# A change to a kernel

A Trainium2 kernel in raw Bass. Each change is traced through the code before it is run; then its result is given, and at the end why.

## The inputs

From the reference program:

~~~python
kernel_name = 'mk_gnn_preln_d1_gnn_r8_5a9f36'
_drawn_inputs = setup_inputs
def setup_inputs(seed: int=0):
    np.random.seed(seed)
    _w = jnp.asarray
    def _rec_inputs():
        import jax
        import jax.numpy as jnp
        _gk = jax.random.key(seed)
        x = -0.000202 + 1 * jax.random.normal(jax.random.fold_in(_gk, 1), (6250, 64), jnp.float32)
        src = jax.random.randint(jax.random.fold_in(_gk, 2), (200000,), 0, 6250, jnp.int32)
        dst = jax.random.randint(jax.random.fold_in(_gk, 3), (200000,), 0, 6250, jnp.int32)
        _o = jnp.argsort(dst, stable=True)
        src = src[_o]
        dst = dst[_o]
        return (x, src, dst)
    x, src, dst = _rec_inputs()
    def _L0_gnn_setup():
        import jax, jax.numpy as jnp
        import numpy as np
        N_NODES = 12500
        N_EDGES = 200000
        D = 64
        def _ngcf_conv(x, W1, W2, src, dst, n_nodes):
            ones = jnp.ones(src.shape[0], dtype=x.dtype)
            deg_out = jnp.clip(jax.ops.segment_sum(ones, src, num_segments=n_nodes), 1.0)
            deg_in = jnp.clip(jax.ops.segment_sum(ones, dst, num_segments=n_nodes), 1.0)
            norm = jax.lax.rsqrt(deg_out[src] * deg_in[dst])
            h_src = x[src]
            h_dst = x[dst]
            msg = (h_src @ W1 + h_src * h_dst @ W2) * norm[:, None]
            agg = jax.ops.segment_sum(msg, dst, num_segments=n_nodes)
            return x @ W1 + agg
        key = jax.random.key(seed)
        ks = jax.random.split(key, 8)
        s = 1.0 / np.sqrt(D)
        return {'x': jax.random.normal(ks[0], (N_NODES, D), dtype=jnp.float32), 'edge_src': jax.random.randint(ks[1], (N_EDGES,), 0, N_NODES, dtype=jnp.int32), 'edge_dst': jax.random.randint(ks[2], (N_EDGES,), 0, N_NODES, dtype=jnp.int32), 'W1_1': jax.random.normal(ks[3], (D, D), dtype=jnp.float32) * s, 'W2_1': jax.random.normal(ks[4], (D, D), dtype=jnp.float32) * s, 'W1_2': jax.random.normal(ks[5], (D, D), dtype=jnp.float32) * s, 'W2_2': jax.random.normal(ks[6], (D, D), dtype=jnp.float32) * s}
    _L0_gnn_all = _L0_gnn_setup()
    _L0_gnn_in = {k: v for k, v in _L0_gnn_all.items() if k in ('W1_1', 'W2_1', 'W1_2', 'W2_2')}
    del _L0_gnn_all
    return {'x': x, 'src': src, 'dst': dst, 'L0_gnn_W1_1': _L0_gnn_in['W1_1'], 'L0_gnn_W2_1': _L0_gnn_in['W2_1'], 'L0_gnn_W1_2': _L0_gnn_in['W1_2'], 'L0_gnn_W2_2': _L0_gnn_in['W2_2']}
def setup_inputs(seed=0):
    import zlib
    import numpy as np
    out = dict(_drawn_inputs(seed))
    spreads = {}
    factors = {}
    for name, (base, spread) in spreads.items():
        noise = np.random.default_rng([zlib.crc32(name.encode()), seed]).standard_normal(out[name].shape)
        drawn = base * np.exp(spread * noise) if base else spread * noise
        out[name] = jnp.asarray(drawn.astype(out[name].dtype))
    for name, factor in factors.items():
        out[name] = (out[name] * factor).astype(out[name].dtype)
    return out
~~~

## The kernel

This version passes the check below. Parts that the changes do not touch are left out, as marked.

~~~python
from contextlib import ExitStack
import concourse.bass as bass
from concourse import mybir
from concourse.alu_op_type import AluOpType as ALU
FP32 = mybir.dt.float32
# ... lines 6 to 11 stand in the diff
U16 = mybir.dt.uint16
ACT = mybir.ActivationFunctionType
AX = mybir.AxisListType
NODES, D, EDGES = 6250, 64, 200000
P, Q = 125, 50
BLOCKS = 49
WORDS = 16
PERWORD = 8
GROUPS = BLOCKS * WORDS
TILES, ROWS = 7, 112
PER_TILE = BLOCKS // TILES
SPAN = 384
STEPS = SPAN // 128
BSTEPS = WORDS * STEPS
GRAIN = 16
ROWLEN = 1600
# ... lines 28 to 43 stand in the diff
KEYLEN = GROUPS * STEPS * 2
STACKLEN = 2 * PER_TILE * SPAN
MID = 24
# ... lines 47 to 51 left out
class Chain:
    def __init__(self, eng, sem):
        self.eng, self.sem, self.n = eng, sem, 0
    def __call__(self, ins):
        self.n += 1
        ins.then_inc(self.sem, 1)
# ... lines 58 to 61 left out
def node_rows(dram, s, b0, b1):
    rows = 32
    if b1 == BLOCKS and b0 == BLOCKS - 1:
        rows = len(range(128 * b0 + s, NODES, 4))
# ... lines 66 to 76 left out
def fast_path(nc, c, x, src, dst, weights, out, flag):
    def sb(name, shape, dt):
        return c.enter_context(nc.sbuf_tensor(name, shape, dt))
    def ps(name, shape, dt=FP32):
        return c.enter_context(nc.psum_tensor(name, shape, dt))
    def sem(name):
        return c.enter_context(nc.semaphore(name))
# ... lines 84 to 86 left out
    dst_main = dst.rearrange("(p c) -> p c", p=SROWS)
    words = sb("words", [128, BLOCKS, Q, WORDS], U16)
# ... lines 89 to 108 stand in the diff
    group0 = sb("group0", [ROWS, TILES], FP32)
    offset = sb("offset", [ROWS, TILES], FP32)
    before = sb("before", [ROWS, TILES], FP32)
    begin = sb("begin", [ROWS, TILES], FP32)
    begin_i = sb("begin_i", [ROWS, TILES], U32)
    ident = sb("ident", [128, 128], FP32)
    identb = sb("identb", [128, 128], BF16)
# ... lines 116 to 126 stand in the diff
    rstd = sb("rstd", [128, BLOCKS], FP32)
    bound = sb("bound", [128, 1], FP32)
# ... lines 129 to 142 left out
    fine = []
# ... lines 144 to 148 left out
    los_flat = los[:].rearrange("p a s c -> p (a s c)")
    los_1, los_2 = los_flat[:, BSTEPS * 128:2 * BSTEPS * 128], los_flat[:, 2 * BSTEPS * 128:]
    dst_i = los_2[0:SROWS, 0:2 * ROWLEN].bitcast(I32)
    later = los_2[0:SROWS, 2 * ROWLEN:2 * ROWLEN + GROUPS]
    first = los_2[0:SROWS, 2 * ROWLEN + GROUPS:2 * ROWLEN + 3 * GROUPS].bitcast(FP32)
    window = los_1[0:ROWS, 0:2 * TILES * SAMPLES].bitcast(I32).rearrange("p (t e) -> p t e", t=TILES)
# ... lines 155 to 175 stand in the diff
    g1 = [work_f[:, (4 + i) * D:(5 + i) * D] for i in range(2)]
    pair = [work_f[:, (6 + 2 * i) * D:(8 + 2 * i) * D].rearrange("p (k f) -> p k f", k=2) for i in range(2)]
    pair_t = [work_f[:, (10 + 2 * i) * D:(12 + 2 * i) * D] for i in range(2)]
    slab = [ps(f"slab{i}", [128, 512]) for i in range(2)]
    diff = [ps(f"diff{i}", [128, 2, 512]) for i in range(2)]
    turn_t = ps("turn_t", [128, 512])
    iota_bank = ps("iota_bank", [128, 512])
    bound_ps = turn_t[:, 3 * 128:3 * 128 + D]
# ... lines 184 to 191 left out
    consts = sem("consts")
# ... lines 193 to 196 left out
    x_in = sem("x_in")
    later_ready = sem("later_ready")
    rows_counted = sem("rows_counted")
    row_ready = sem("row_ready")
    window_in = [sem(f"window_in{i}") for i in range(2)]
# ... lines 202 to 222 stand in the diff
    act_steps = sem("act_steps")
    wabs_ready = sem("wabs_ready")
# ... lines 225 to 233 stand in the diff
    hi0_ready = sem("hi0_ready")
    parts0_ready = sem("parts0_ready")
# ... lines 236 to 249 left out
    totals_ready = sem("totals_ready")
    totals_summed = sem("totals_summed")
# ... lines 252 to 266 stand in the diff
    def pairs_of(u):
        return (STEPS * (u + 1) + 1) // 2
# ... lines 269 to 271 left out
    with nc.Block() as block:
        @block.sync
        def _(sp):
            def load_x():
                sp.wait_ge(x_zeroed, 1)
                for s in range(4):
                    for b0, b1 in ((0, BLOCKS - 1), (BLOCKS - 1, BLOCKS)):
                        part, n = node_rows(x, s, b0, b1)
                        sp.dma_start(x_sb[32 * s:32 * s + n, b0:b1], part).then_inc(x_in, 16)
# ... lines 281 to 299 left out
            for b0, b1 in STORES:
                sp.wait_ge(y_ready, b1)
                for s in range(4):
                    part, n = node_rows(out, s, b0, b1)
                    sp.dma_start(part, x_sb[32 * s:32 * s + n, b0:b1]).then_inc(y_out, 16)
# ... lines 305 to 307 left out
        def _(pool):
            nc.gpsimd.iota(first, [[PERWORD, GROUPS]], base=0, channel_multiplier=0,
                           allow_small_or_imprecise_dtypes=True).then_inc(consts, 1)
            nc.gpsimd.iota(group0[:], [[PERWORD * ROWS, TILES]], base=0, channel_multiplier=PERWORD,
                           allow_small_or_imprecise_dtypes=True).then_inc(consts, 1)
            nc.gpsimd.iota(iota_p[:], [[1, 4], [4, 32]], base=0, channel_multiplier=0,
                           allow_small_or_imprecise_dtypes=True).then_inc(consts, 1)
            nc.gpsimd.iota(of_v[:, 1], [[1, Q - 1]], base=-MID, channel_multiplier=0,
                           allow_small_or_imprecise_dtypes=True).then_inc(consts, 1)
            nc.gpsimd.iota(part_i[:], [[0, 1]], base=0, channel_multiplier=1).then_inc(consts, 1)
            nc.gpsimd.iota(word_no[:], [[1, WORDS]], base=0, channel_multiplier=0,
                           allow_small_or_imprecise_dtypes=True).then_inc(consts, 1)
            nc.gpsimd.memset(identb[:], 0.0).then_inc(consts, 1)
            nc.gpsimd.memset(ident[:], 0.0).then_inc(consts, 1)
# ... lines 322 to 330 stand in the diff
                nc.gpsimd.indirect_dma_start(
                    out=window[:, t, :], out_offset=None, in_=stab,
                    in_offset=bass.IndirectOffsetOnAxis(ap=row_i[:, t:t + 1], axis=0)).then_inc(
                        window_in[min(t, 1)], 16)
            def fetch(t, k):
# ... lines 336 to 358 stand in the diff
                fetch(0, k)
            for t in range(1, TILES):
                find_window(t)
# ... lines 362 to 388 stand in the diff
            v(nc.vector.tensor_copy(iota_pairs, iota_p[:].bitcast(FP32)))
            v(nc.vector.tensor_scalar(part_i[:], part_i[:], 31, None, ALU.bitwise_and))
# ... lines 391 to 396 left out
            nc.vector.tensor_tensor(out=select[:].rearrange("p (w v) -> p w v", w=WORDS),
                                    in0=of_v[:, 2].unsqueeze(1).to_broadcast([96, WORDS, Q - 1]),
                                    in1=mask[:].unsqueeze(2).to_broadcast([96, WORDS, Q - 1]),
                                    op=ALU.mult).then_inc(select_ready, 1)
            dve.wait_ge(dst_in, 32)
# ... lines 402 to 408 stand in the diff
            def find_begin(t0, t1):
                dve.wait_ge(window_in[min(t0, 1)], 16 * (t1 - t0))
                for t in range(t0, t1):
                    v(nc.vector.tensor_scalar(junk[:, t], window[:, t], group0[:, t:t + 1], None,
                                              ALU.is_lt, ALU.add, accum_out=before[:, t:t + 1]))
                v(nc.vector.scalar_tensor_tensor(begin[:, t0:t1], row_f[:, t0:t1], float(SAMPLES), before[:, t0:t1],
# ... lines 415 to 478 stand in the diff
            def second_scale():
                dve.wait_ge(bound_ready, 1)
                v(nc.vector.tensor_reduce(out=bound[:], in_=bound_ps, axis=AX.X, op=ALU.max))
                v(nc.vector.tensor_scalar(bound[:], bound[:], 2.0 ** -60, None, ALU.max))
                v(nc.vector.tensor_scalar(power[:].bitcast(I32), bound[:].bitcast(I32), 0x7F800000, None,
                                          ALU.bitwise_and))
                v(nc.vector.tensor_scalar(scale1[:].bitcast(I32), power[:].bitcast(I32), -1.0, float(254 << 23),
                                          ALU.mult, ALU.add))
                v(nc.vector.tensor_scalar(scale1[:], scale1[:], 2.0 ** 14, None, ALU.mult))
                v(nc.vector.tensor_scalar(unscale1[:], power[:], 2.0 ** -14 / UNIT, None, ALU.mult))
            def unpack(n):
# ... lines 490 to 493 left out
                for s in range(4):
                    to = tile_words[:, n % 2, :, 8 * s:8 * s + 8]
                    if s == 0:
                        ins = nc.vector.tensor_scalar(to, packed, 0x03030303, None, ALU.bitwise_and)
                    else:
                        ins = nc.vector.tensor_scalar(to, packed, 2 * s, 0x03030303, ALU.logical_shift_right,
# ... lines 500 to 539 stand in the diff
                                        in1=rdo_sc0[:, qs].unsqueeze(2).to_broadcast([128, PIECE, D]),
                                        op=ALU.mult).then_inc(scaled_ready, 1)
            def low_piece(i):
                qs = slice(i * PIECE, (i + 1) * PIECE)
                dve.wait_ge(hi0_ready, i + 1)
                nc.vector.tensor_tensor(out=parts0[:, qs, D:2 * D], in0=scaled[:, qs], in1=parts0[:, qs, 0:D],
                                        op=ALU.subtract).then_inc(parts0_ready, 1)
# ... lines 547 to 553 left out
            def sums(n):
# ... lines 555 to 561 left out
                nc.vector.scalar_tensor_tensor(s_sum[a], acc[a][:, D:2 * D], unscale, s_hi[a],
                                               ALU.mult, ALU.add).then_inc(s_ready, 1)
# ... lines 564 to 590 left out
            for n in range(POSITIONS + 1):
                if n > 0:
                    finish(n - 1)
                if n == BLOCKS:
                    dve.wait_ge(root_ready, BLOCKS)
                    nc.vector.tensor_reduce(out=totals[:, 1:2], in_=deg_in[:], axis=AX.X,
                                            op=ALU.add).then_inc(totals_ready, 1)
# ... lines 598 to 608 left out
        def _(pe):
            pe.wait_ge(later_ready, 1)
            for t in range(TILES):
                ins = nc.tensor.matmul(row_ps[0:ROWS, t:t + 1], later[:, t * ROWS:(t + 1) * ROWS], onesb[0:SROWS],
                                       start=True, stop=True)
            ins.then_inc(rows_counted, 1)
            def turn(t):
                pe.wait_ge(p_saved, t + 1)
                if t:
                    pe.wait_ge(keys_ready, t)
                for j in range(STEPS):
                    ins = nc.tensor.matmul(turn_t[:, j * ROWS:(j + 1) * ROWS], p_rows[:, j * 128:(j + 1) * 128],
                                           identb[0:ROWS, 0:ROWS], start=True, stop=True)
                ins.then_inc(turned, 1)
            def weigh_hots(m):
                if m >= 2:
                    pe.wait_ge(weights_ready, m - 1)
                for bank, (u, k) in enumerate(slots(m)):
                    i, t, j = u % 2, u // UPT, u // 2 % PER_TILE
                    if i == 0 and k == 0:
                        pe.wait_ge(stack_in[t % 2][j], 48 * (t // 2 + 1))
                    ins = nc.tensor.matmul(diff[m % 2][:, bank, 0:HALF],
                                           stack[0:80, t % 2, j, k * 128:(k + 1) * 128],
                                           select[0:80, i * HALF:(i + 1) * HALF], start=True, stop=True)
                ins.then_inc(diff_ready, 1)
            def products(u):
                for m in pairs_beside(u):
# ... lines 636 to 654 stand in the diff
                weigh_hots(m)
            for u in range(UNITS):
# ... lines 657 to 663 stand in the diff
            pe.wait_ge(slab_saved, UNITS)
# ... lines 665 to 671 left out
            def weigh(n):
                a = n % 2
                pe.wait_ge(t_saved, n + 1)
                if n >= 2:
                    if n - 2 < BLOCKS:
                        pe.wait_ge(z_used, n - 1)
                    else:
                        pe.wait_ge(y_ready, n - 1 - BLOCKS)
                        pe.wait_ge(z_used, BLOCKS)
                nc.tensor.matmul(turn_z[a][:, 0:D], pair_t[a], wt[:, n // BLOCKS], start=True,
                                 stop=True).then_inc(z_ready, 1)
            for n in range(POSITIONS):
# ... lines 684 to 690 left out
                for q in range(BLOCKS):
                    if n == 0 and q % PIECE == 0:
                        pe.wait_ge(parts0_ready, q // PIECE + 1)
                    if n == BLOCKS and q == BLOCKS - 1:
                        pe.wait_ge(parts1_ready, BLOCKS)
                    ins = nc.tensor.matmul(acc[a][:, 0:width], tiles[:, a, q], parts[:, q, 0:width],
# ... lines 697 to 705 left out
                ins.then_inc(acc_ready, 1)
            turn_pair(POSITIONS - 1)
            weigh(POSITIONS - 1)
# ... lines 709 to 723 stand in the diff
                nc.scalar.activation(to, turn_t[:, 0:STEPS * ROWS].rearrange("e (j i) -> e j i", j=STEPS)
                                     .unsqueeze(3).to_broadcast([128, STEPS, ROWS, 2]), ACT.Copy).then_inc(keys_ready, 1)
            def save_weights(m):
                act.wait_ge(diff_ready, m + 1)
# ... lines 728 to 749 stand in the diff
                for m in pairs_beside(u):
                    save_weights(m)
                if u in SAVE_AFTER:
# ... lines 753 to 761 stand in the diff
            act.wait_ge(deg_ready, 1)
            nc.scalar.activation(rdo[:], rdo[:], ACT.Sqrt).then_inc(deg_rooted, 1)
            for i in range(BLOCKS // PIECE):
                qs = slice(i * PIECE, (i + 1) * PIECE)
                act.wait_ge(scaled_ready, i + 1)
                nc.scalar.activation(parts0[:, qs, 0:D], scaled[:, qs], ACT.Copy).then_inc(hi0_ready, 1)
            def save_t(n):
# ... lines 769 to 771 left out
                nc.scalar.activation(pair_t[n % 2], t_ps[n % 2][:, 0:128], ACT.Copy).then_inc(t_saved, 1)
            for n in range(POSITIONS + 1):
                if n:
                    save_t(n - 1)
                    if n - 1 < BLOCKS:
                        act.wait_ge(g1_ready, n)
                        nc.scalar.activation(parts1[:, n - 1, 0:D], g1[(n - 1) % 2], ACT.Copy).then_inc(hi1_ready, 1)
                        nc.scalar.activation(h[:, n - 1], turn_z[(n - 1) % 2][:, 0:D], ACT.Relu,
                                             scale=rdi[:, n - 1:n]).then_inc(z_used, 1)
# ... lines 781 to 791 left out
def general_start(nc, c, x, src, dst, weights, out):
    kit = Kit()
    def sb(name, shape, dt, c=c):
        return c.enter_context(nc.sbuf_tensor(name, shape, dt))
    def ps(name, shape, c=c, dt=FP32):
        return c.enter_context(nc.psum_tensor(name, shape, dt))
    def sem(name, c=c):
        return c.enter_context(nc.semaphore(name))
    kit.sb, kit.ps, kit.sem = sb, ps, sem
# ... lines 801 to 811 left out
    with ExitStack() as c1:
        sq = sb("e_sq", [P, Q, D], FP32, c1)
        mean = sb("e_mean", [P, Q], FP32, c1)
        var = sb("e_var", [P, Q], FP32, c1)
        loaded = sem("e_loaded", c1)
        steps = sem("e_steps", c1)
        squared = sem("e_squared", c1)
        var_ready = sem("e_var_ready", c1)
        std_ready = sem("e_std_ready", c1)
# ... lines 821 to 861 left out
def general_path(nc, kit):
    x_v, out_v, src, dst = kit.x_v, kit.out_v, kit.src, kit.dst
    sb, ps, sem, tally = kit.sb, kit.ps, kit.sem, kit.tally
    ident, ones, wt, h, rdo, rdi = kit.ident, kit.ones, kit.wt, kit.h, kit.rdo, kit.rdi
    TILES = EDGES // P
# ... lines 867 to 884 left out
        rows = sb("e_rows", [P, D], FP32, c)
# ... lines 886 to 916 left out
                added = sem(name + "added", c1)
# ... lines 918 to 993 left out
        turned = sem("e_turned", c)
# ... lines 995 to 998 left out
        h_ready = sem("e_h_ready", c)
        for n, (to, r) in enumerate(((src, rdo), (dst, rdi))):
# ... lines 1001 to 1092 left out
~~~

## The check

Each version is built for the chip and then run in the instruction-level simulator with its race detector on. The run must end, and the outputs must be finite and agree with the reference within bounds. A version can fail by a data race, a semaphore race, a deadlock, NaN or inf, wrong values, a read of memory that it has not written, or a refusal by the build. The simulator fills memory that was never written with NaN and refuses most reads of bytes that still belong to an earlier tile.

## Change 1, to the kernel above

~~~diff
--- before.py
+++ after.py
@@ -6,6 +6,7 @@
 BF16 = mybir.dt.bfloat16
 FP16 = mybir.dt.float16
 FP8 = mybir.dt.float8e4
+FP8E5 = mybir.dt.float8e5
 I32 = mybir.dt.int32
 U32 = mybir.dt.uint32
 I16 = mybir.dt.int16
@@ -28,16 +29,20 @@
 SROWS = EDGES // ROWLEN
 SAMPLES = ROWLEN // GRAIN
 LASTBEGIN = (EDGES - SPAN) // GRAIN
-QW = 50
-LOS_RING = 6
+LOS_RING = 3
 HOT_RING = 4
+SAVED_RING = 3
 EARLY_TILES = 4
 EPS = 1e-5
 UNIT = 2.0 ** -9
+EDGE_UNIT = 2.0 ** -13
+BOTH = 1.0 + 0x3C / 1024.0
+MAGIC = 2.0 ** 23
 SC0 = 2.0 ** 12
 PITCH = 130
 PIECE = 7
 HALF = 8 * (Q - 1)
+COLS = HALF + Q - 1
 UNITS = 2 * BLOCKS
 USTEPS = BSTEPS // 2
 UPT = 2 * PER_TILE
@@ -89,20 +94,20 @@
     x_sb = sb("x_sb", [128, BLOCKS, D], FP32)
     h = sb("h", [128, BLOCKS, D], FP32)
     late = sb("late", [128, BLOCKS * PITCH], FP16)
-    los = sb("los", [128, LOS_RING, USTEPS, 128], BF16)
-    hots = sb("hots", [128, HOT_RING, 2, USTEPS, QW], BF16)
+    los = sb("los", [128, LOS_RING, BSTEPS, 128], BF16)
+    hots = sb("hots", [128, HOT_RING, USTEPS, Q - 1], FP16)
+    saved = sb("saved", [128, SAVED_RING, COLS], FP32)
     mixed = sb("mixed", [128, KEYLEN + STACKLEN], BF16)
     work = sb("work", [128, 4 * SPAN], I32)
     p_rows = sb("p_rows_sb", [ROWS, SPAN], BF16)
-    q_rows = sb("q_rows", [ROWS, 2, SPAN], FP16)
+    q_rows = sb("q_rows", [ROWS, SPAN], FP16)
     rows = sb("rows", [ROWS, 3, SPAN], FP16)
     select = sb("select", [96, WORDS * (Q - 1)], FP16)
     part_i = sb("part_i", [96, 1], I32)
     part_f = sb("part_f", [96, 1], FP32)
     word_no = sb("word_no", [96, WORDS], FP32)
     mask = sb("mask", [96, WORDS], FP32)
-    minus_mid = sb("minus_mid", [128, 1], FP32)
-    hist = sb("hist", [128, Q - 1], FP32)
+    hist = sb("hist", [128, Q - 1], I32)
     last = sb("last", [SROWS, 1], FP32)
     row_f = sb("row_f", [ROWS, TILES], FP32)
     row_i = sb("row_i", [ROWS, TILES], U32)
@@ -116,11 +121,10 @@
     iota_p = sb("iota_p", [128, 128], BF16)
     onesb = sb("onesb", [128, 1], BF16)
     ones = sb("ones", [128, 1], FP32)
-    sixteens = sb("sixteens", [128, 128], BF16)
-    bias = sb("bias", [128, HALF], BF16)
     wt = sb("wt", [128, 2, D], FP32)
     eps = sb("eps", [128, 1], FP32)
-    row_sum = sb("row_sum", [128, BLOCKS], FP32)
+    stats = sb("stats", [128, BLOCKS, 6], FP32)
+    spread = sb("spread", [128, 2, BLOCKS], FP32)
     neg_mean = sb("neg_mean", [128, BLOCKS], FP32)
     var = sb("var", [128, BLOCKS], FP32)
     std = sb("std", [128, BLOCKS], FP32)
@@ -155,21 +159,18 @@
     samples = los_1[0:SROWS, 2 * TILES * SAMPLES:2 * (TILES + 1) * SAMPLES].bitcast(I32)
     junk = los_1[0:ROWS, 2 * (TILES + 1) * SAMPLES:(3 * TILES + 2) * SAMPLES].rearrange("p (t e) -> p t e", t=TILES)
     words_late = flat_words[:, (BLOCKS - 3) * Q * WORDS:].bitcast(FP32)
-    squares = words_late[:, 0:PIECE * D].rearrange("p (q f) -> p q f", f=D)
     wabs = words_late[:, 448:512]
     norms = words_late[:, 512:640]
     of_v = words_late[0:96, 640:640 + 3 * (Q - 1)].rearrange("p (k v) -> p k v", k=3)
     parts0 = los_flat[:, 0:BLOCKS * PITCH].bitcast(FP16).rearrange("p (q c) -> p q c", c=PITCH)
-    scaled = (hots[:].rearrange("p a k s c -> p (a k s c)")[:, 0:2 * BLOCKS * D].bitcast(FP32)
-              .rearrange("p (q f) -> p q f", f=D))
+    scaled = los_flat[:, 128 * 64:128 * 64 + 2 * BLOCKS * D].bitcast(FP32).rearrange("p (q f) -> p q f", f=D)
     keys = mixed[:, 0:KEYLEN].rearrange("p (s t) -> p s t", t=2)
     stack = mixed[:, KEYLEN:KEYLEN + STACKLEN].bitcast(FP16).rearrange("p (a j e) -> p a j e", a=2, j=PER_TILE)
     tiles = mixed[:, 0:Q * 128].bitcast(FP8).rearrange("p (a q c) -> p a q c", a=2, c=128)
     tile_words = mixed[:, 0:Q * 128].bitcast(I32).rearrange("p (a q c) -> p a q c", a=2, c=32)
-    p_i = work[0:ROWS, 0:SPAN]
-    q_i = work[0:ROWS, SPAN:2 * SPAN]
+    q_i = work[0:ROWS, 0:SPAN]
+    p_i = work[0:ROWS, SPAN:2 * SPAN]
     place = work[0:ROWS, 2 * SPAN:3 * SPAN].bitcast(FP32)
-    inside = work[0:ROWS, 3 * SPAN:4 * SPAN].bitcast(FP32)
     work_f = work[:].bitcast(FP32)
     s_hi = [work_f[:, i * D:(i + 1) * D] for i in range(2)]
     s_sum = [work_f[:, (2 + i) * D:(3 + i) * D] for i in range(2)]
@@ -202,21 +203,20 @@
     begin_ready = sem("begin_ready")
     fine_in = [sem(f"fine_in{t}") for t in range(TILES)]
     low_bits = sem("low_bits")
-    q_bits = sem("q_bits")
     p_saved = sem("p_saved")
-    q_saved = sem("q_saved")
+    place_ready = sem("place_ready")
+    exact_ready = sem("exact_ready")
     rows_ready = sem("rows_ready")
     stack_zeroed = sem("stack_zeroed")
     stack_in = [[sem(f"stack_in{a}_{j}") for j in range(PER_TILE)] for a in range(2)]
     select_ready = sem("select_ready")
     diff_ready = sem("diff_ready")
     weights_ready = sem("weights_ready")
+    words_copied = sem("words_copied")
     hist_added = sem("hist_added")
-    pads_zeroed = sem("pads_zeroed")
     turned = sem("turned")
     keys_ready = sem("keys_ready")
     los_ready = sem("los_ready")
-    hots_ready = sem("hots_ready")
     slab_ready = sem("slab_ready")
     slab_saved = sem("slab_saved")
     dve_steps = sem("dve_steps")
@@ -225,9 +225,10 @@
     bound_ready = sem("bound_ready")
     var_ready = sem("var_ready")
     std_ready = sem("std_ready")
+    rstd_ready = sem("rstd_ready")
     pool_steps = sem("pool_steps")
-    summed = sem("summed")
-    squared = sem("squared")
+    stats_ready = sem("stats_ready")
+    h_ready = sem("h_ready")
     deg_ready = sem("deg_ready")
     deg_rooted = sem("deg_rooted")
     scaled_ready = sem("scaled_ready")
@@ -252,15 +253,17 @@
     y_ready = sem("y_ready")
     y_out = sem("y_out")
     POSITIONS = 2 * BLOCKS
-    DECODE_AFTER = [{UPT * t + 4 + 2 * part: t + 1 for t in range(TILES - 1)} for part in range(3)]
-    SAVE_AFTER = {UPT * t + 4: t + 1 for t in range(TILES - 1)}
-    TURN_AFTER = {UPT * t + 6: t + 1 for t in range(TILES - 1)}
-    KEYS_AFTER = {UPT * t + 7: t + 1 for t in range(TILES - 1)}
+    BEGIN = [max(0, UPT * t - 4) for t in range(TILES - 1)]
+    DECODE = {u0 + after: (t + 1, step) for t, u0 in enumerate(BEGIN) for step, after in enumerate((0, 1, 2, 3, 4, 8, 9))}
+    WEIGH_BESIDE = {u0 // 2 + 4: t + 1 for t, u0 in enumerate(BEGIN)}
+    SAVE_AFTER = {u0 + 4: t + 1 for t, u0 in enumerate(BEGIN)}
+    TURN_AFTER = {u0 + 6: t + 1 for t, u0 in enumerate(BEGIN)}
+    KEYS_AFTER = {u0 + 7: t + 1 for t, u0 in enumerate(BEGIN)}
     FETCH_AFTER = {4 + 2 * (t - 2) + k: (t, k) for t in range(2, TILES) for k in range(2)}
-    FIRST_SCALE, BOUND, SECOND_SCALE = 10, 12, 16
-    NORM_SUM, NORM_CENTRE, NORM_VAR, NORM_STD, NORM_RSTD, NORM_OUT = 18, 22, 27, 42, 45, 47
-    def hist_lag(u):
-        return max(2, 5 - u // UPT)
+    FIRST_SCALE, BOUND, SECOND_SCALE = 5, 12, 8
+    STATS, PER_BLOCK = 6, 4
+    NORM = {u: n for n, u in enumerate(u for u in range(38, UNITS) if u not in DECODE)}
+    STD_AFTER = 55
     STORES = ((0, 16), (16, 32), (32, 42), (42, 48), (48, 49))
     def slots(m):
         return [((2 * m + i) // STEPS, (2 * m + i) % STEPS) for i in range(2)]
@@ -322,9 +325,8 @@
             pool.wait_ge(consts, 8)
             nc.gpsimd.affine_select(out=identb[:], in_=identb[:], compare_op=ALU.not_equal, fill=1.0,
                                     base=0, pattern=[[-1, 128]], channel_multiplier=1).then_inc(consts, 1)
-            nc.gpsimd.memset(sixteens[:], 256.0).then_inc(consts, 1)
-            nc.gpsimd.memset(bias[:, 0:HALF], 256.0).then_inc(consts, 1)
-            nc.gpsimd.memset(minus_mid[:], -float(MID)).then_inc(consts, 1)
+            nc.gpsimd.memset(hist[:].bitcast(FP32), float(2 ** 21)).then_inc(hist_added, 1)
+            nc.gpsimd.memset(words[:, :, Q - 1:Q, :], 0).then_inc(consts, 1)
             pool.wait_ge(row_ready, 1)
             pool.wait_ge(samples_out, 32)
             def find_window(t):
@@ -336,23 +338,67 @@
                 nc.gpsimd.indirect_dma_start(
                     out=fine[t][:, k], out_offset=None, in_=(src_rows, dst_rows)[k],
                     in_offset=bass.IndirectOffsetOnAxis(ap=begin_i[:, t:t + 1], axis=0)).then_inc(fine_in[t], 16)
-            def ones_of(u):
-                pool.wait_ge(weights_ready, pairs_of(u))
-                nc.gpsimd.tensor_scalar(hots[:, u % HOT_RING, 1], hots[:, u % HOT_RING, 0], 1.0, None,
-                                        ALU.min).then_inc(hots_ready, 1)
+            def keep_words(u):
+                pool.wait_ge(slab_saved, u + 1)
+                pool.wait_ge(hist_added, u + 1)
+                nc.gpsimd.tensor_tensor(out=hist[:], in0=hist[:], in1=saved[:, u % SAVED_RING, 0:Q - 1].bitcast(I32),
+                                        op=ALU.add).then_inc(hist_added, 1)
+                low = saved[:, u % SAVED_RING, Q - 1:COLS].bitcast(U16).rearrange("p (w q k) -> p q w k", w=8, k=2)
+                nc.gpsimd.tensor_copy(words[:, u // 2, 0:Q - 1, 8 * (u % 2):8 * (u % 2) + 8],
+                                      low[:, :, :, 0]).then_inc(words_copied, 1)
             p = Chain(pool, pool_steps)
-            def norm_part(i, step):
+            def decode(t, step):
+                sources, targets = fine[t][:, 0], fine[t][:, 1]
+                if step == 0:
+                    pool.wait_ge(fine_in[t], 32)
+                    pool.wait_ge(rows_ready, t)
+                    pool.wait_ge(p_saved, t)
+                    p(nc.gpsimd.tensor_scalar(q_i, sources, -63.5, 1.0 / 128, ALU.add, ALU.mult))
+                elif step == 1:
+                    p(nc.gpsimd.tensor_scalar(p_i, q_i, -128.0, None, ALU.mult))
+                elif step == 2:
+                    nc.gpsimd.tensor_tensor(out=p_i, in0=p_i, in1=sources, op=ALU.add).then_inc(low_bits, 1)
+                elif step == 3:
+                    p(nc.gpsimd.tensor_scalar(q_rows[:], q_i, -float(MID), None, ALU.add))
+                elif step == 4:
+                    nc.gpsimd.tensor_scalar(place, targets, offset[:, t:t + 1], 2048.0, ALU.add,
+                                            ALU.mult).then_inc(place_ready, 1)
+                elif step == 5:
+                    pool.wait_ge(exact_ready, t)
+                    p(nc.gpsimd.tensor_tensor(out=rows[:, 1], in0=q_rows[:], in1=rows[:, 0], op=ALU.mult))
+                else:
+                    nc.gpsimd.tensor_tensor(out=rows[:, 2], in0=q_rows[:], in1=rows[:, 1],
+                                            op=ALU.mult).then_inc(rows_ready, 1)
+            def norm_part(n):
+                mean_e, mean_o = stats[:, :, 1], stats[:, :, 4]
+                if n == 0:
+                    pool.wait_ge(stats_ready, BLOCKS)
+                    p(nc.gpsimd.tensor_tensor(out=neg_mean[:], in0=mean_e, in1=mean_o, op=ALU.add))
+                    p(nc.gpsimd.tensor_tensor(out=spread[:, 0], in0=mean_e, in1=mean_o, op=ALU.subtract))
+                elif n == 1:
+                    p(nc.gpsimd.tensor_scalar(neg_mean[:], neg_mean[:], -0.5, None, ALU.mult))
+                    p(nc.gpsimd.tensor_tensor(out=spread[:, 0], in0=spread[:, 0], in1=spread[:, 0], op=ALU.mult))
+                elif n == 2:
+                    p(nc.gpsimd.tensor_tensor(out=spread[:, 1], in0=stats[:, :, 2], in1=stats[:, :, 5], op=ALU.add))
+                    p(nc.gpsimd.tensor_scalar(spread[:, 0], spread[:, 0], D / 4.0, None, ALU.mult))
+                    nc.gpsimd.tensor_tensor(out=var[:], in0=spread[:, 0], in1=spread[:, 1],
+                                            op=ALU.add).then_inc(var_ready, 1)
+                i, step = (n - 3) // 3, (n - 3) % 3
+                if n < 3 or i >= BLOCKS // PIECE:
+                    return
                 qs = slice(i * PIECE, (i + 1) * PIECE)
                 if step == 0:
-                    pool.wait_ge(summed, i + 1)
-                    p(nc.gpsimd.tensor_scalar(neg_mean[:, qs], row_sum[:, qs], -1.0 / D, None, ALU.mult))
                     p(nc.gpsimd.tensor_tensor(out=h[:, qs], in0=x_sb[:, qs],
                                               in1=neg_mean[:, qs].unsqueeze(2).to_broadcast([128, PIECE, D]),
                                               op=ALU.add))
+                elif step == 1:
+                    if i == 0:
+                        pool.wait_ge(rstd_ready, 1)
+                    p(nc.gpsimd.tensor_tensor(out=h[:, qs], in0=h[:, qs],
+                                              in1=rstd[:, qs].unsqueeze(2).to_broadcast([128, PIECE, D]),
+                                              op=ALU.mult))
                 else:
-                    if i:
-                        pool.wait_ge(var_ready, i)
-                    nc.gpsimd.tensor_tensor(out=squares, in0=h[:, qs], in1=h[:, qs], op=ALU.mult).then_inc(squared, 1)
+                    nc.gpsimd.tensor_scalar(h[:, qs], h[:, qs], 0.0, None, ALU.max).then_inc(h_ready, 1)
             find_window(0)
             pool.wait_ge(begin_ready, 1)
             for k in range(2):
@@ -362,27 +408,27 @@
             nc.gpsimd.affine_select(out=ident[:], in_=ident[:], compare_op=ALU.not_equal, fill=1.0,
                                     base=0, pattern=[[-1, 128]], channel_multiplier=1).then_inc(consts, 1)
             nc.gpsimd.memset(eps[:], EPS).then_inc(consts, 1)
+            pool.wait_ge(consts, 12)
+            nc.gpsimd.memset(norms[0:D], 165.0).then_inc(consts, 1)
+            pool.wait_ge(consts, 13)
+            nc.gpsimd.memset(norms[D:128], 1254.0).then_inc(consts, 1)
             pool.wait_ge(consts, 14)
-            nc.gpsimd.memset(norms[0:D], 165.0).then_inc(consts, 1)
-            pool.wait_ge(consts, 15)
-            nc.gpsimd.memset(norms[D:128], 1254.0).then_inc(consts, 1)
-            pool.wait_ge(consts, 16)
             nc.gpsimd.memset(x_sb[:, BLOCKS - 1:BLOCKS], 0.0).then_inc(x_zeroed, 1)
             pool.wait_ge(begin_ready, 2)
             for k in range(2):
                 fetch(1, k)
             for u in range(UNITS):
-                ones_of(u)
+                keep_words(u)
                 if u in FETCH_AFTER:
                     fetch(*FETCH_AFTER[u])
-                if u >= NORM_CENTRE and u - NORM_CENTRE < 2 * (BLOCKS // PIECE):
-                    norm_part((u - NORM_CENTRE) // 2, (u - NORM_CENTRE) % 2)
+                if u in DECODE:
+                    decode(*DECODE[u])
+                if u in NORM:
+                    norm_part(NORM[u])
         @block.vector
         def _(dve):
             v = Chain(dve, dve_steps)
             nc.vector.memset(stack[0:96], 0.0).then_inc(stack_zeroed, 1)
-            nc.vector.memset(hots[:, :, :, :, Q - 1:QW], 0.0).then_inc(pads_zeroed, 1)
-            nc.vector.memset(hist[:], 0.0).then_inc(hist_added, 1)
             nc.vector.memset(onesb[:], 1.0)
             v(nc.vector.memset(ones[:], 1.0))
             dve.wait_ge(consts, 8)
@@ -402,7 +448,7 @@
             nc.vector.tensor_copy(samples, dst_i[:, GRAIN - 1:ROWLEN:GRAIN]).then_inc(samples_ready, 1)
             v(nc.vector.tensor_copy(last[:], dst_i[:, ROWLEN - 1:ROWLEN]))
             nc.vector.tensor_scalar(later, first, last[:, 0:1], None, ALU.is_gt).then_inc(later_ready, 1)
-            v(nc.vector.tensor_scalar(offset[:], group0[:], -1.0, 3.0, ALU.mult, ALU.add))
+            v(nc.vector.tensor_scalar(offset[:], group0[:], -1.0, 1.0, ALU.mult, ALU.add))
             dve.wait_ge(rows_counted, 1)
             v(nc.vector.tensor_scalar(row_f[:], row_ps[0:ROWS, 0:TILES], float(SROWS - 1), None, ALU.min))
             nc.vector.tensor_copy(row_i[:], row_f[:]).then_inc(row_ready, 1)
@@ -415,64 +461,38 @@
                                                  ALU.mult, ALU.add))
                 nc.vector.tensor_scalar(begin_i[:, t0:t1], begin[:, t0:t1], float(LASTBEGIN), None,
                                         ALU.min).then_inc(begin_ready, 1)
-            def decode_source(t):
-                dve.wait_ge(fine_in[t], 32)
-                if t:
-                    dve.wait_ge(p_saved, t)
-                    dve.wait_ge(q_saved, t)
-                nc.vector.tensor_scalar(p_i, fine[t][:, 0], 127, None, ALU.bitwise_and).then_inc(low_bits, 1)
-                nc.vector.tensor_scalar(q_i, fine[t][:, 0], 7, None,
-                                        ALU.logical_shift_right).then_inc(q_bits, 1)
-            def decode_place(t):
-                v(nc.vector.tensor_scalar(place, fine[t][:, 1], offset[:, t:t + 1], 2048.0, ALU.add, ALU.mult))
-                v(nc.vector.scalar_tensor_tensor(inside, place, 3 * 2048.0, place, ALU.is_ge, ALU.mult))
-                if t:
-                    for j in range(PER_TILE):
-                        dve.wait_ge(stack_in[(t - 1) % 2][j], 48 * ((t - 1) // 2 + 1))
-                v(nc.vector.scalar_tensor_tensor(rows[:, 0].bitcast(I16), inside, 10 * 2048.0, inside, ALU.is_le,
-                                                 ALU.mult))
-            def decode_rows(t):
-                dve.wait_ge(q_saved, t + 1)
-                nc.vector.tensor_tensor(out=rows[:, 1], in0=q_rows[:, 0], in1=rows[:, 0], op=ALU.mult)
-                nc.vector.tensor_tensor(out=rows[:, 2], in0=q_rows[:, 1], in1=rows[:, 0],
-                                        op=ALU.mult).then_inc(rows_ready, 1)
-            def low_hots(u):
-                steps = slice(u * USTEPS, (u + 1) * USTEPS)
-                dve.wait_ge(keys_ready, u // UPT + 1)
-                if u >= LOS_RING:
-                    dve.wait_ge(slab_ready, u - LOS_RING + 1)
-                key = keys[:, steps, :].unsqueeze(2).to_broadcast([128, USTEPS, 64, 2])
+            def decode_first():
+                sources, targets = fine[0][:, 0], fine[0][:, 1]
+                dve.wait_ge(fine_in[0], 32)
+                v(nc.vector.tensor_scalar(q_i, sources, -63.5, 1.0 / 128, ALU.add, ALU.mult))
+                nc.vector.scalar_tensor_tensor(p_rows[:], q_i, -128.0, sources, ALU.mult, ALU.add).then_inc(p_saved, 1)
+                v(nc.vector.tensor_scalar(place, targets, offset[:, 0:1], 2048.0, ALU.add, ALU.mult))
+                v(nc.vector.scalar_tensor_tensor(rows[:, 0].bitcast(U16), place, 8 * 2048.0, place, ALU.is_le, ALU.mult))
+                v(nc.vector.scalar_tensor_tensor(rows[:, 1], q_i, -float(MID), rows[:, 0], ALU.add, ALU.mult))
+                nc.vector.scalar_tensor_tensor(rows[:, 2], q_i, -float(MID), rows[:, 1], ALU.add,
+                                               ALU.mult).then_inc(rows_ready, 1)
+            def weigh(t):
+                dve.wait_ge(place_ready, t)
+                for j in range(PER_TILE):
+                    dve.wait_ge(stack_in[(t - 1) % 2][j], 48 * ((t - 1) // 2 + 1))
+                nc.vector.scalar_tensor_tensor(rows[:, 0].bitcast(U16), place, 8 * 2048.0, place, ALU.is_le,
+                                               ALU.mult).then_inc(exact_ready, 1)
+            def low_hots(b):
+                steps = slice(b * BSTEPS, (b + 1) * BSTEPS)
+                dve.wait_ge(keys_ready, b // PER_TILE + 1)
+                if b >= LOS_RING:
+                    dve.wait_ge(slab_ready, 2 * (b - LOS_RING + 1))
+                key = keys[:, steps, :].unsqueeze(2).to_broadcast([128, BSTEPS, 64, 2])
                 val = (iota_ps.rearrange("e (v t) -> e v t", t=2).unsqueeze(1)
-                       .to_broadcast([128, USTEPS, 64, 2]))
-                nc.vector.tensor_tensor(out=los[:, u % LOS_RING].rearrange("e s (v t) -> e s v t", t=2),
+                       .to_broadcast([128, BSTEPS, 64, 2]))
+                nc.vector.tensor_tensor(out=los[:, b % LOS_RING].rearrange("e s (v t) -> e s v t", t=2),
                                         in0=key, in1=val, op=ALU.is_equal).then_inc(los_ready, 1)
-            def add_hist(u):
-                dve.wait_ge(slab_saved, u + 1)
-                dve.wait_ge(hist_added, u + 1)
-                nc.vector.tensor_tensor(out=hist[:], in0=slab[u % 2][:, HALF:HALF + BLOCKS], in1=hist[:],
-                                        op=ALU.add).then_inc(hist_added, 1)
-            def norm_part(u):
-                i = u - NORM_SUM
-                if 0 <= i < BLOCKS // PIECE:
-                    qs = slice(i * PIECE, (i + 1) * PIECE)
-                    if i == 0:
-                        dve.wait_ge(x_in, 16 * 8)
-                    nc.vector.tensor_reduce(out=row_sum[:, qs], in_=x_sb[:, qs], axis=AX.X,
-                                            op=ALU.add).then_inc(summed, 1)
-                i = (u - NORM_VAR) // 2
-                if (u - NORM_VAR) % 2 == 0 and 0 <= i < BLOCKS // PIECE:
-                    qs = slice(i * PIECE, (i + 1) * PIECE)
-                    dve.wait_ge(squared, i + 1)
-                    nc.vector.tensor_reduce(out=var[:, qs], in_=squares, axis=AX.X, op=ALU.add).then_inc(var_ready, 1)
-                if u == NORM_RSTD:
-                    dve.wait_ge(std_ready, 1)
-                    v(nc.vector.reciprocal(rstd[:], std[:]))
-                i = u - NORM_OUT
-                if 0 <= i < BLOCKS // PIECE:
-                    qs = slice(i * PIECE, (i + 1) * PIECE)
-                    v(nc.vector.scalar_tensor_tensor(h[:, qs], h[:, qs], 0.0,
-                                                     rstd[:, qs].unsqueeze(2).to_broadcast([128, PIECE, D]),
-                                                     ALU.max, ALU.mult))
+            def norm_stats(b):
+                if b == STATS:
+                    dve.wait_ge(x_in, 16 * 8)
+                for q in range(PER_BLOCK * (b - STATS), min(PER_BLOCK * (b - STATS + 1), BLOCKS)):
+                    if q >= 0:
+                        nc.vector.bn_stats(stats[:, q], x_sb[:, q]).then_inc(stats_ready, 1)
             def first_scale():
                 dve.wait_ge(w_in, 64)
                 nc.vector.scalar_tensor_tensor(wabs, wt[:, 0], -1.0, wt[:, 0], ALU.mult, ALU.max).then_inc(wabs_ready, 1)
@@ -500,40 +520,35 @@
                                                       ALU.bitwise_and)
                 ins.then_inc(tile_ready, 1)
             find_begin(0, 1)
-            decode_source(0)
-            decode_place(0)
-            decode_rows(0)
-            added = 0
-            for u in range(UNITS):
-                low_hots(u)
-                while added <= u - hist_lag(u):
-                    add_hist(added)
-                    added += 1
-                if u == 1:
+            decode_first()
+            for b in range(BLOCKS):
+                low_hots(b)
+                if b == 0:
                     find_begin(1, TILES)
-                for part, decode in enumerate((decode_source, decode_place, decode_rows)):
-                    if u in DECODE_AFTER[part]:
-                        decode(DECODE_AFTER[part][u])
-                if u == FIRST_SCALE:
+                if b in WEIGH_BESIDE:
+                    weigh(WEIGH_BESIDE[b])
+                if b == FIRST_SCALE:
                     first_scale()
-                if u == SECOND_SCALE:
+                if b == SECOND_SCALE:
                     second_scale()
-                norm_part(u)
-            dve.wait_ge(slab_saved, 4)
-            dve.wait_ge(los_ready, UNITS)
+                norm_stats(b)
+                if b == STD_AFTER // 2 + 2:
+                    dve.wait_ge(std_ready, 1)
+                    nc.vector.reciprocal(rstd[:], std[:]).then_inc(rstd_ready, 1)
+            dve.wait_ge(words_copied, 4)
+            dve.wait_ge(los_ready, BLOCKS)
             dve.wait_ge(diff_ready, UNITS * STEPS // 2)
             unpack(0)
-            while added < UNITS:
-                add_hist(added)
-                added += 1
             dve.wait_ge(hist_added, UNITS + 1)
             nc.vector.tensor_scalar(rdo[:], hist[:], 1.0, None, ALU.max).then_inc(deg_ready, 1)
             nc.vector.memset(parts0[:, :, 128:129], 1.0 / UNIT)
             nc.vector.tensor_reduce(out=totals[:, 0:1], in_=hist[:], axis=AX.X, op=ALU.add)
+            dve.wait_ge(words_copied, UNITS)
             unpack(1)
             dve.wait_ge(deg_rooted, 1)
             v(nc.vector.reciprocal(rdo[:], rdo[:]))
             v(nc.vector.tensor_scalar(rdo_sc0[:], rdo[:], SC0, None, ALU.mult))
+            dve.wait_ge(h_ready, BLOCKS // PIECE)
             def scaled_piece(i):
                 qs = slice(i * PIECE, (i + 1) * PIECE)
                 nc.vector.tensor_tensor(out=scaled[:, qs], in0=h[:, qs],
@@ -636,19 +651,17 @@
                     weigh_hots(m)
                 if u >= 2:
                     pe.wait_ge(slab_saved, u - 1)
-                    pe.wait_ge(hist_added, u)
+                pe.wait_ge(weights_ready, pairs_of(u))
+                pe.wait_ge(los_ready, u // 2 + 1)
                 mine = slab[u % 2][:]
-                nc.tensor.matmul(mine[:, 0:HALF], sixteens[:], bias[:], start=True, stop=False, skip_group_check=True)
-                pe.wait_ge(los_ready, u + 1)
-                pe.wait_ge(hots_ready, u + 1)
                 for step in range(USTEPS):
                     group = step // STEPS
-                    both = bass.AP(mine.tensor, mine.offset + group * BLOCKS,
-                                   [mine.ap[0], [HALF - group * BLOCKS, 2], [1, BLOCKS]])
-                    ins = nc.tensor.matmul(both, los[:, u % LOS_RING, step], hots[:, u % HOT_RING, :, step, 0:BLOCKS],
-                                           start=False, stop=(step == USTEPS - 1), skip_group_check=True)
+                    to = bass.AP(mine.tensor, mine.offset, [mine.ap[0], [(group + 1) * BLOCKS, 2], [1, BLOCKS]])
+                    pairs = hots[:, u % HOT_RING, step].bitcast(FP8E5).rearrange("e (v k) -> e k v", k=2)
+                    ins = nc.tensor.matmul(to, los[:, u // 2 % LOS_RING, u % 2 * USTEPS + step], pairs,
+                                           start=(step == 0), stop=(step == USTEPS - 1), skip_group_check=True)
                 ins.then_inc(slab_ready, 1)
-            pe.wait_ge(consts, 11)
+            pe.wait_ge(consts, 9)
             turn(0)
             pe.wait_ge(select_ready, 1)
             for m in range(4):
@@ -657,7 +670,7 @@
                 products(u)
                 if u == BOUND:
                     pe.wait_ge(wabs_ready, 1)
-                    pe.wait_ge(consts, 16)
+                    pe.wait_ge(consts, 14)
                     nc.tensor.matmul(bound_ps, norms, wabs, start=True, stop=True).then_inc(bound_ready, 1)
                 if u in TURN_AFTER:
                     turn(TURN_AFTER[u])
@@ -709,15 +722,9 @@
         @block.scalar
         def _(act):
             def save_source(t):
-                act.wait_ge(low_bits, t + 1)
-                if t:
-                    act.wait_ge(turned, t)
+                act.wait_ge(low_bits, t)
+                act.wait_ge(turned, t)
                 nc.scalar.activation(p_rows[:], p_i, ACT.Copy).then_inc(p_saved, 1)
-                act.wait_ge(q_bits, t + 1)
-                if t:
-                    act.wait_ge(rows_ready, t)
-                nc.scalar.activation(q_rows[:, 0], q_i, ACT.Copy, bias=-float(MID))
-                nc.scalar.activation(q_rows[:, 1], q_i, ACT.Square, bias=minus_mid[0:ROWS, 0:1]).then_inc(q_saved, 1)
             def save_keys(t):
                 act.wait_ge(turned, t + 1)
                 to = keys[:, t * ROWS * STEPS:(t + 1) * ROWS * STEPS, :].rearrange("e (i j) d -> e j i d", j=STEPS)
@@ -728,22 +735,18 @@
                 (u, k), (u1, k1) = slots(m)
                 if u1 >= HOT_RING:
                     act.wait_ge(slab_ready, u1 - HOT_RING + 1)
-                to = hots[:, u % HOT_RING, 0, k]
-                step = ((u1 - u) * 2 * USTEPS + k1 - k) * QW
-                nc.scalar.activation(bass.AP(to.tensor, to.offset, [to.ap[0], [step, 2], [STEPS * QW, 8], [1, BLOCKS]]),
+                to = hots[:, u % HOT_RING, k]
+                step = ((u1 - u) * USTEPS + k1 - k) * BLOCKS
+                nc.scalar.activation(bass.AP(to.tensor, to.offset, [to.ap[0], [step, 2], [STEPS * BLOCKS, 8], [1, BLOCKS]]),
                                      diff[m % 2][:, :, 0:HALF].rearrange("p i (g v) -> p i g v", v=BLOCKS),
-                                     ACT.Relu, scale=1.0 / UNIT).then_inc(weights_ready, 1)
+                                     ACT.Relu, scale=BOTH / EDGE_UNIT).then_inc(weights_ready, 1)
             def save_words(u):
                 act.wait_ge(slab_ready, u + 1)
-                half_words = slab[u % 2][:].bitcast(U16)
-                low = bass.AP(half_words.tensor, half_words.offset,
-                              [half_words.ap[0], [2, Q], [2 * BLOCKS, 8]])
-                nc.scalar.activation(words[:, u // 2, :, 8 * (u % 2):8 * (u % 2) + 8], low,
-                                     ACT.Copy).then_inc(slab_saved, 1)
-            act.wait_ge(consts, 12)
-            save_source(0)
+                if u >= SAVED_RING:
+                    act.wait_ge(words_copied, u - SAVED_RING + 1)
+                nc.scalar.activation(saved[:, u % SAVED_RING], slab[u % 2][:, 0:COLS], ACT.Copy,
+                                     bias=MAGIC).then_inc(slab_saved, 1)
             save_keys(0)
-            act.wait_ge(pads_zeroed, 1)
             for m in range(4):
                 save_weights(m)
             for u in range(UNITS):
@@ -753,9 +756,9 @@
                     save_source(SAVE_AFTER[u])
                 if u in KEYS_AFTER:
                     save_keys(KEYS_AFTER[u])
-                if u == NORM_STD:
-                    act.wait_ge(var_ready, BLOCKS // PIECE)
-                    act.wait_ge(consts, 16)
+                if u == STD_AFTER:
+                    act.wait_ge(var_ready, 1)
+                    act.wait_ge(consts, 14)
                     nc.scalar.activation(std[:], var[:], ACT.Sqrt, scale=1.0 / D,
                                          bias=eps[:, 0:1]).then_inc(std_ready, 1)
                 save_words(u)
~~~

### Trace

1. Hunks in diff order.
- Constants: `LOS_RING` 6→3 (slots now `BSTEPS` long), `SAVED_RING = 3`, `EDGE_UNIT`, `BOTH`, `MAGIC`, `COLS` = 441.
- Buffers: `hots` becomes FP16 without pads, `saved` is new, `hist` becomes I32, `stats`/`spread` are new, and `bias`, `sixteens`, `minus_mid`, `inside` go.
- Aliases: `scaled` moves into `los_flat`, `squares` goes, `q_i`/`p_i` swap.
- Semaphores: `place_ready`, `exact_ready`, `words_copied`, `rstd_ready`, `stats_ready`, `h_ready` in; `q_bits`, `q_saved`, `pads_zeroed`, `hots_ready`, `summed`, `squared` out.
- Schedule: `BEGIN`, `DECODE`, `WEIGH_BESIDE`, `NORM`, `STD_AFTER` = 55, `SECOND_SCALE` = 8 (now a block).
- Pool: `keep_words`, `decode`, `norm_part`, and a shift of `consts`.
- Vector: `decode_first`, `weigh`, `low_hots(b)`, `norm_stats`, a new tail.
- PE: FP8E5 pairs written to slab columns 0..440.
- Scalar: new scale in `save_weights`, `save_words` into `saved`, std at unit 55.

2. `consts`. Eight initial increments, `identb` select 9, words memset 10, `ident` select 11, `eps` 12, norms 13 and 14. Waits 9, 12, 13, 14 name those events. Counts agree.

3. Does the pad memset hit live aliases in `words_late`? Pad column 49 of blocks 46, 47, 48 is fp32 392..399, 792..799, 1192..1199. `wabs` is 448..511, `norms` 512..639, `of_v` 640..786. Disjoint. Where `fine` lives is left out.

4. Histogram arithmetic. `saved` holds 2^23 + n, bits 0x4B000000 + n. Adding 98 of them: 98·0x4B = 7350, which is 182 mod 256; the seed 2^21 is 0x4A000000, 74; 182 + 74 = 256, so the high byte wraps to 0 and `hist` is the plain count. The Trainium skill's GPSIMD page states that an add of all 32-bit integer operands on that engine is exact and wrapping. Exact.

5. Weights. `rows[:, 0]` bits k·2048, k = 1..8, are fp16 2^(2k−15), from 2^-13. Scaled by `BOTH / EDGE_UNIT` they become 4^j·(1+60/1024): low byte 0x3C (e5m2 1.0), high byte 4^j. View `e (v k) -> e k v` sends k=0 to columns 0..48 and k=1 to (group+1)·49. `start=(step == 0)` clears the bank's bits, so each later group overwrites first and then adds. This holds. Negative `place` written as U16 needs clamping to 0, on which the Trainium skill does not say anything.

6. `scaled` at los_flat 8192..14463 against `parts0` 0..6369: disjoint. Writes follow `dve.wait_ge(hist_added, UNITS + 1)`, which implies `slab_saved` 98, so PE has finished with `los`. Ring: `slab_ready >= 2 * (b - LOS_RING + 1)` for b=3 is 2, both units of block 0. `find_begin(1, TILES)` runs after b=0 and before b=1 overwrites `los_1`. Sound.

7. Bank of `turn_t`. `bound_ps` is columns 384..447 of the same bank. The Vector engine reads it in `second_scale` after `low_hots(8)`. PE's `turn(2)` comes after products(16), since `TURN_AFTER` = {6, 16, 30, ...}. products(16) asks `los_ready` 9, raised by `low_hots(8)` and so ahead of the read. `turn(2)` also waits `p_saved` 3 and `keys_ready` 2; `p_saved` 3 goes back to Pool's `low_bits` at unit 12, not past the Vector read. No printed wait orders the read with that PE write. The columns differ, but the Trainium skill's PSUM page says two engines in one bank and quadrant collide whatever the address. This is a possible conflict: the reduce is short, while PE first has 24 matmuls to run.

8. Decode slots. `BEGIN` = 0, 10, 24, 38, 52, 66. For t=1: units 0,1,2,3,4,8,9. Step 5 at unit 8 waits `exact_ready` 1, from `weigh(1)` at b=4. `low_hots(4)` needs `slab_ready` 4, and `weigh(1)` needs `place_ready` 1 from unit 4. Both come before Pool's unit 8, so no cycle here. Keys for tile 1 come after unit 7, first needed at unit 14.

9. Saved ring. `save_words(u)` waits `words_copied >= u - 2` for u ≥ 3. `keep_words(u)` waits `slab_saved` u+1 and `hist_added` u+1. At u=3 ACT needs `keep_words(0)`. Hence ACT may finish at most three `save_words` beyond Pool's last copy.

10. Norm schedule on Pool. `DECODE` holds 38,39,40,41,42,46,47, then 52..56, 60, 61, then 66..70, 74, 75. `NORM` numbers the free units from 38: 43→0, 44→1, 45→2, 48→3, 49→4, 50→5. At n=2 (unit 45), `var_ready` becomes 1. At n=3 (unit 48), i=0, step=0 centres h. At n=4 (unit 49), i=(4−3)//3=0 and step=1, so Pool executes `pool.wait_ge(rstd_ready, 1)`.

11. Who raises `rstd_ready`? Only the Vector engine, at `if b == STD_AFTER // 2 + 2`, b = 29, after `dve.wait_ge(std_ready, 1)`. Who raises `std_ready`? Only ACT, inside its unit loop at `u == STD_AFTER`, 55. Can ACT reach unit 55 with Pool standing at unit 49? Pool's loop calls `keep_words(49)` before `norm_part(4)`, so `words_copied` is 50.
- `save_words(52)` asks 50: passes.
- `save_words(53)` asks `words_copied >= 53 - 3 + 1` = 51, which is `keep_words(50)`, behind Pool's wait.

ACT is in program order, so unit 55 and its Sqrt are never reached.

12. Is there another way out? The Vector queue stops too: `low_hots(29)` needs `slab_ready` 54, and even past that `std_ready` stays 0. PE: products(54) waits `slab_saved` 53, met by `save_words(52)`, and products(55) waits 54, which never comes. No other instruction increments `rstd_ready`, `std_ready` or `words_copied`. The cycle is Pool(49) → Vector(29) → ACT(55) → ACT `save_words(53)` → Pool `keep_words(50)`. It does not depend on timing.

13. Statistics feeding it: blocks 6 to 18 issue `bn_stats` four per block, 4·12+1 = 49 increments, so `stats_ready` 49 is met well before unit 43. Pool therefore does arrive at the `rstd_ready` wait.

14. Weighing. The bank overlap of step 7 is possible only on some schedules. The cycle of steps 10 to 12 is closed on every schedule: the norm parts start consuming `rstd` at Pool unit 49, six units before the unit where ACT makes std, while the ring lets ACT run only three units beyond Pool's copies. The forecast is that the run stops with all engines waiting.

Verdict before the run: it deadlocks (chance of passing: 4 in 100).

### Result

The version failed with a data race.

~~~text
PsumBankConflict: PSUM bank conflict (core 0): PE WRITE(turn_t) and the earlier DVE READ(turn_t) both use PSUM bank 6, partitions 0-31, and nothing orders them: the earlier instruction is DVE instruction #55 and engine PE is only synchronized with DVE instructions through #54.
Prior Instruction I-995 : DVE TensorReduce wait:S[bound_ready]>=1 out=[dt.float32@bound_set:[[1, 128], [1, 1]]] in=[dt.float32@turn_t_set+384:[[512, 128], [1, 64]]] op=AluOpType.max axis=AxisListType.X  update:S[dve_steps]++1
Current Instruction I-3646 :  PE Matmult wait:S[keys_ready]>=2 out=[dt.float32@turn_t_set:[[512, 128], [1, 112]]] in=[dt.bfloat16@identb_set:[[128, 112], [1, 112]], dt.bfloat16@p_rows_sb_set:[[384, 112], [1, 128]]] start_tensor_calc=True stop_tensor_calc=True tile_size=(128, 128) tile_position=(0, 0) 
~~~

## Trying a fix

Step 7 found it: DVE #55 is the `bound_ps` reduce placed behind `low_hots(8)` by `SECOND_SCALE` 8; PE's `turn(2)`, with `keys_ready` 2, knows only #54. Block 7 puts the read before `los_ready` 9. The unreached cycle of steps 10 to 12 needs an earlier `STD_AFTER`.

~~~diff
--- before.py
+++ after.py
@@ -261,8 +261,8 @@
     KEYS_AFTER = {u0 + 7: t + 1 for t, u0 in enumerate(BEGIN)}
     FETCH_AFTER = {4 + 2 * (t - 2) + k: (t, k) for t in range(2, TILES) for k in range(2)}
-    FIRST_SCALE, BOUND, SECOND_SCALE = 5, 12, 8
+    FIRST_SCALE, BOUND, SECOND_SCALE = 5, 12, 7
     STATS, PER_BLOCK = 6, 4
     NORM = {u: n for n, u in enumerate(u for u in range(38, UNITS) if u not in DECODE)}
-    STD_AFTER = 55
+    STD_AFTER = 47
     STORES = ((0, 16), (16, 32), (32, 42), (42, 48), (48, 49))
     def slots(m):
~~~

`products(16)` waits for `los_ready` 9, now raised after the reduce. At block 7 the bound matmul needs only `los_ready` 7, so it still arrives. `var_ready` comes from Pool unit 45, ACT takes the root at 47, and Vector at block 25 needs `slab_ready` 46, all reachable before Pool's wait at unit 49. The clamping of negative `place` and the left-out tail remain risks. Chance of passing: 73 in 100.

The patched version passed the check.

The pass shows the order from the reduce to `turn(2)` and a run that ends, though not on a chip. It cures the conflict by placement: the `los_ready` wait now covers the read. In return, `low_hots(8)` now stands behind the bound matmul of unit 12. The `STD_AFTER` hunk opens the cycle by recount; no run tested either hunk alone.

## Why change 1 failed

The PSUM page gives the rule: two engines must be kept apart by bank and quadrant, even at disjoint columns. On a chip, overlap would raise `PSUM_COLLISION` and could corrupt the reduce. Whether these two would overlap in time was not run. The old kernel was protected because `products(20)` waited for `low_hots(20)`, issued after the reduce at unit 16.

The trace in hindsight. Step 7 found the exact pair and showed that no wait orders it. Step 14 went wrong in weighing it: "possible only on some schedules". A short reduce against 24 matmuls does not help, since the detector reports the missing order, which exists on every schedule. `turn(2)`, after unit 16, also comes before the blocked Pool wait at unit 49, so the conflict ended the run first.

The deadlock of steps 10 to 12 holds on recount, but no run showed it. Its rule is that ACT must take the root late enough for `var_ready` and early enough for the ring. Pool raises `var_ready` at unit 45, after `save_words(45)`. With Pool standing at unit 49, ACT gets no further than the wait in `save_words(53)`. The patched version takes the root at unit 47, between the two.

To carry over. When a change moves either of two engines' accesses to one PSUM bank and quadrant along a pipeline, recompute which instruction of the first engine the second engine's waits reach, directly or through other engines, and whether it lies before or after the first access. An unordered pair counts as a fault at the place where it is met, however unlikely the overlap looks.
